# A change to a kernel

A Trainium2 kernel in raw Bass. Each change is traced through the code before it is run; then its result is given, and at the end why.

## The inputs

From the reference program:

~~~python
kernel_name = 'mk_hybrid_d1_jaxref_r4_37da21'
~~~

The reference program's inputs, by name, type and shape:

~~~text
L0_attn_a_x: float32 [2, 2048, 256]
L0_attn_a_Wqkv: float32 [256, 192]
L0_attn_a_Wout: float32 [64, 256]
L0_attn_a_bout: float32 [256]
L0_attn_b_Wq: float32 [256, 256]
L0_attn_b_bq: float32 [256]
L0_attn_b_Wk: float32 [256, 256]
L0_attn_b_bk: float32 [256]
L0_attn_b_Wv: float32 [256, 256]
L0_attn_b_bv: float32 [256]
L0_attn_b_Wo: float32 [256, 256]
L0_attn_b_bo: float32 [256]
L0_ffn_ln_gamma: float32 [256]
L0_ffn_ln_beta: float32 [256]
L0_ffn_abel_w: float32 [256, 256]
L0_ffn_abel_b: float32 [256]
L0_ffn_moe_gate_w: float32 [256, 8]
L0_ffn_moe_gate_b: float32 [8]
L0_ffn_ew1: float32 [8, 256, 512]
L0_ffn_eb1: float32 [8, 512]
L0_ffn_ew2: float32 [8, 512, 256]
L0_ffn_eb2: float32 [8, 256]
L0_ffn_gens: float32 [3, 256, 256]
L0_ffn_gc_w: float32 [512, 1]
L0_ffn_gc_b: float32 [1]
~~~

## The kernel

This version passes the check below. Parts that the changes do not touch are left out, as marked.

~~~python
from collections import namedtuple
from contextlib import ExitStack
import concourse.bass as bass
from concourse import mybir
F32, F32R, BF16, I32 = mybir.dt.float32, mybir.dt.float32r, mybir.dt.bfloat16, mybir.dt.int32
ACT, ALU, AX = mybir.ActivationFunctionType, mybir.AluOpType, mybir.AxisListType
P = 128
EPS = 1e-5
# ... lines 9 to 14 stand in the diff
    HD = d["L0_attn_a_Wout"].shape[0]
    E, _, H = d["L0_ffn_ew1"].shape
    NROT = d["L0_ffn_gens"].shape[0]
    HEADS = 8
    DH = HD // HEADS
    T = B * N
    NT = T // P
    BT = N // P
    KC = C // P
    HC = H // P
    GT = BANK // P
    NG = NT // GT
    SLOTS = 2 * T // P + E - 1
    REGION = T + P
    CW = C + 2
    WORK = 7168
    ROUTE = 669
# ... lines 32 to 37 stand in the diff
            return ctx.enter_context(nc.sbuf_tensor(name, shape, dt))
        taken = []
        def sem(name):
            taken.append(nc.alloc_semaphore(name))
            return taken[-1]
# ... lines 43 to 52 left out
        rows = under("rows", [P, 2, 2, (KC + HC) * P], F32)
# ... lines 54 to 64 left out
        eb1p = sb("eb1p", [2 * QROW + E, H], BF16)
        eb2p = sb("eb2p", [2 * QROW + E, C], BF16)
        abbp = sb("abbp", [2 * QROW + 1, C + E], BF16)
        vbp = sb("vbp", [2 * QROW + 1, C], BF16)
        sel = sb("sel", [2 * QROW + E, E, P], BF16)
        wa_low = under("wa_low", [P, KC * C], F32)
        wa = sb("wa", [P, KC, C])
        wvo_low = under("wvo_low", [P, KC * C], F32)
        wvo = sb("wvo", [P, KC, C])
        qbias = sb("qbias", [P, KC])
        gam = sb("gam", [P, KC])
        ident = sb("ident", [P, P])
# ... lines 77 to 93 left out
        work = sb("work", [P, WORK])
        bank = ctx.enter_context(nc.psum_tensor("bank", [P, 8, BANK], F32))
# ... lines 96 to 103 left out
        x_in = sem("x_in")
        class Arena:
            def __init__(self, flat):
                self.flat, self.at = flat, 0
            def take(self, *shape, dt=F32, rows=P):
                n = 1
                for s in shape:
                    n *= s
                w = n if dt in (F32, I32) else (n + 1) // 2
                v = self.flat[0:rows, self.at:self.at + w]
                self.at += w
                assert self.at <= self.flat.shape[1], self.at
                if dt != F32:
                    v = v.bitcast(dt)
                if len(shape) == 2:
                    v = v.rearrange("p (a b) -> p a b", a=shape[0])
                if len(shape) == 3:
                    v = v.rearrange("p (a b c) -> p a b c", a=shape[0], b=shape[1])
                return v
# ... lines 123 to 134 left out
        def turn_half(pe, n, b):
            e, hs = half(n)
            for c in range(KC):
                for h in range(HH):
                    last = pe.transpose(bank[:, b, (c * HH + h) * P:(c * HH + h + 1) * P],
                                        ew2[:, hs.start + h, e, c * P:(c + 1) * P], ident[:])
# ... lines 141 to 151 left out
        def copy(eng, o, i, scale=1.0):
            return eng.activation(o, i, ACT.Copy, scale=scale)
        def raised(eng, o, i):
            return eng.activation(o, i, ACT.Copy, bias=1.0)
        def weights():
            a = Arena(flat(xh))
# ... lines 158 to 160 left out
            AT = a.take(NROT, KC, C)
            X = a.take(NROT, KC, C)
            eye = a.take(KC, C)
# ... lines 164 to 179 stand in the diff
            p2 = a2.take(H, rows=E, dt=BF16)
            gsum = a2.take(NROT * KC)
            gmx, gall, gtop = a2.take(1), a2.take(1), a2.take(1, rows=1)
            thr = a2.take(24)
            cmp = a2.take(24)
            sf, scf, scale = a2.take(1), a2.take(1), a2.take(1)
            sqi = a2.take(1, dt=I32)
            ki = a2.take(24, dt=I32)
# ... lines 188 to 194 stand in the diff
            dve = sem("dve_order")
            g_mx, g_row, g_top, g_all, A_ok, AT_ps, AT_ok = sem("g_mx"), sem("g_row"), sem("g_top"), sem("g_all"), sem("A_ok"), sem("AT_ps"), sem("AT_ok")
            horner_ps, X_ok, s_ok = sem("horner_ps"), sem("X_ok"), sem("s_ok")
            A2_ps, A2_ok, A3_ps, A3_ok, A3T_ps, A3T_ok = (sem("A2_ps"), sem("A2_ok"), sem("A3_ps"), sem("A3_ok"),
                                                          sem("A3T_ps"), sem("A3T_ok"))
            poly_ok, b_ok = sem("poly_ok"), sem("b_ok")
# ... lines 201 to 212 stand in the diff
                    one = lambda k: d[k].rearrange("(o n) -> o n", o=1)
                    colv = lambda k: d[k].rearrange("(c p) -> p c", p=P)
# ... lines 215 to 227 stand in the diff
                        sp.dma_start(gcw[:, h, :], d["L0_ffn_gc_w"][(1 - h) * C:(2 - h) * C, :].rearrange("n o -> (o n)")
                                     .partition_broadcast(P)).then_inc(w_small, 16)
                    sp.dma_start(gcb[:], d["L0_ffn_gc_b"].partition_broadcast(P)).then_inc(w_small, 16)
                    sp.wait_ge(w_gens, 16)
# ... lines 232 to 234 left out
                                     ).then_inc(x_in, 16)
                    sp.dma_start(wqkv, d["L0_attn_a_Wqkv"].rearrange("(c p) n -> p c n", p=P)).then_inc(x_in, 16)
# ... lines 237 to 244 stand in the diff
                    for c in range(HC):
                        sp.dma_start(ew2[:, c, :, :], d["L0_ffn_ew2"][:, c * P:(c + 1) * P, :].rearrange("e p h -> p e h")
                                     ).then_inc(w_ew, 16)
# ... lines 248 to 251 left out
                def _(pool):
                    n = 0
                    def then(ins):
                        nonlocal n
                        n += 1
                        ins.then_inc(order, 1)
                        pool.wait_ge(order, n)
# ... lines 259 to 266 left out
                    pool.iota(zi, pattern=[[0, 1]], base=2 * T + 2 * P * (DUMPS - 1), channel_multiplier=2).then_inc(iotas, 1)
                    pool.iota(ji, pattern=[[1, SLOTS]], base=0, channel_multiplier=0).then_inc(iotas, 1)
                    then(pool.memset(ident[:], 0.0))
                    select(ident[:], [[-1, P]], 0, 1, ALU.not_equal, 1.0).then_inc(consts, 1)
# ... lines 271 to 282 left out
                    for q in range(3):
                        then(select(sel[:], [[-1, E], [0, P]], -QROW * q, 1, ALU.not_equal, 1.0))
# ... lines 285 to 290 left out
                    for t in (eb1p, eb2p, abbp, vbp):
                        pool.memset(t[:], 0.0).then_inc(consts, 1)
                @block.vector
                def _(v):
                    n = 0
                    def then(ins):
                        nonlocal n
                        n += 1
                        ins.then_inc(dve, 1)
                        v.wait_ge(dve, n)
                    def parts(o, src, width, rows):
                        r, q = rem[0:rows, 0:width], p2[0:rows, 0:width]
                        then(v.tensor_copy(o[0:rows, :], src))
                        then(v.tensor_tensor(r, src, o[0:rows, :], ALU.subtract))
                        then(v.tensor_copy(q, r))
                        then(v.tensor_copy(o[QROW:QROW + rows, :], q))
                        then(v.tensor_tensor(r, r, q, ALU.subtract))
                        return v.tensor_copy(o[2 * QROW:2 * QROW + rows, :], r)
# ... lines 309 to 315 left out
                    v.wait_ge(w_gens, 16)
# ... lines 317 to 338 left out
                    for q, i in enumerate((3, 2, 1, 0)):
                        for m in range(NROT):
                            v.scalar_tensor_tensor(polys[i][:, m], A[:, m], 1.0 / (3 * i + 1), eye, ALU.mult, ALU.add).then_inc(poly_ok, 1)
                        for m in range(NROT):
                            v.wait_ge(poly_ok, NROT * q + m + 1)
# ... lines 344 to 350 stand in the diff
                        v.tensor_copy(driftb[:, c, :], drift[:, c:c + 1].to_broadcast([P, P])).then_inc(drift_ok, 1)
                    v.wait_ge(consts, 12)
                    then(v.tensor_scalar(eb1s, eb1s, 1.0 / C, None, ALU.mult))
                    then(v.tensor_scalar(frow, frow, 1.0 / C, None, ALU.mult))
                    parts(eb1p, eb1s, H, E)
                    parts(abbp, frow, C + E, 1).then_inc(rows_ok, 1)
# ... lines 357 to 371 left out
                    v.tensor_copy(X[:, 0], bank[:, 6, :].rearrange("p (c j) -> p c j", c=KC)).then_inc(rot_ok, 1)
                    v.wait_ge(rot_Y, 2)
                    v.tensor_copy(R, bank[:, 7, :].rearrange("p (c j) -> p c j", c=KC)).then_inc(rot_ok, 1)
# ... lines 375 to 378 left out
                                                   ALU.mult, ALU.add).then_inc(ew1_ok, 1)
                    v.wait_ge(abw_ps, 1)
# ... lines 381 to 390 stand in the diff
                @block.scalar
                def _(act):
                    act.dma_start(gens, d["L0_ffn_gens"].rearrange("m (c p) j -> p m c j", p=P)).then_inc(w_gens, 16)
                    for m in range(NROT):
                        act.wait_ge(AT_ps, m + 1)
                        copy(act, AT[:, m], bank[:, m, :].rearrange("p (c j) -> p c j", c=KC)).then_inc(AT_ok, 1)
                    for m in range(NROT):
                        act.wait_ge(A3_ps, m + 1)
                        copy(act, A3[:, m], bank[:, m, :].rearrange("p (c j) -> p c j", c=KC)).then_inc(A3_ok, 1)
                    for m in range(NROT):
                        act.wait_ge(A3T_ps, m + 1)
                        copy(act, AT[:, m], bank[:, NROT + m, :].rearrange("p (c j) -> p c j", c=KC)).then_inc(A3T_ok, 1)
                    act.wait_ge(s_ok, 1)
                    s = act.value_load(sqi[0:1, 0:1], min_val=1, max_val=24)
                    with act.Fori(0, s) as i:
                        for m in range(NROT):
                            act.wait_ge(sq_T, i * NROT + (m + 1))
                            copy(act, AT[:, m], bank[:, m, :].rearrange("p (c j) -> p c j", c=KC)).then_inc(ET_ok, 1)
# ... lines 409 to 420 stand in the diff
                def _(pe):
                    def transposed(b, src, m):
                        for kc in range(KC):
                            for ic in range(KC):
                                last = pe.transpose(bank[:, b, kc * C + ic * P:kc * C + (ic + 1) * P],
                                                    src[:, ic, kc * P:(kc + 1) * P], ident[:])
                        return last
                    def product(b, leftT, right):
                        for rc in range(KC):
                            for kc in range(KC):
                                last = pe.matmul(bank[:, b, rc * C:(rc + 1) * C], leftT[:, kc, rc * P:(rc + 1) * P],
                                                 right[:, kc, :], start=(kc == 0), stop=(kc == KC - 1))
                        return last
                    pe.wait_ge(consts, 2)
                    pe.wait_ge(g_mx, 1)
                    pe.transpose(bank[0:1, 7, 0:P], gmx, ident[:]).then_inc(g_row, 1)
# ... lines 437 to 441 left out
                    for m in range(NROT):
                        pe.wait_ge(AT_ok, m + 1)
                        product(NROT + m, AT[:, m], A[:, m]).then_inc(A2_ps, 1)
                    for m in range(NROT):
                        pe.wait_ge(A2_ok, m + 1)
                        product(m, AT[:, m], A2[:, m]).then_inc(A3_ps, 1)
# ... lines 448 to 450 left out
                    for q in range(POLY - 1):
                        for m in range(NROT):
                            pe.wait_ge(A3T_ok, m + 1)
                            pe.wait_ge(X_ok, NROT * q + m + 1)
                            product(m, AT[:, m], X[:, m]).then_inc(horner_ps, 1)
# ... lines 456 to 458 left out
                    with pe.Fori(0, s) as i:
# ... lines 460 to 462 left out
                        for m in range(NROT):
                            pe.wait_ge(ET_ok, i * NROT + (m + 1))
                            product(NROT + m, AT[:, m], X[:, m]).then_inc(sq_Y, 1)
# ... lines 466 to 468 left out
                    product(6, AT[:, 0], X[:, 1]).then_inc(rot_Y, 1)
                    pe.wait_ge(rot_ok, 1)
                    transposed(0, X[:, 0], 0).then_inc(rot_T, 1)
                    pe.wait_ge(rot_TS, 2)
                    product(7, AT[:, 0], X[:, 2]).then_inc(rot_Y, 1)
                    pe.wait_ge(w_small, 16 * 14)
                    pe.wait_ge(w_ew, 16 * (KC + HC))
                    pe.wait_ge(drift_ok, KC)
                    pe.wait_ge(rows_ok, 1)
                    for e in range(E):
                        if e >= 2:
# ... lines 480 to 482 left out
                        pe.matmul(bank[:, 3 + e % 2, :], sel[:, e, :], eb1p[:], start=False, stop=True).then_inc(ew1_ps, 1)
                    pe.wait_ge(rot_ok, 2)
# ... lines 485 to 505 stand in the diff
                    pe.wait_ge(eb2_TS, 1)
                    for c in range(KC):
                        last = pe.matmul(bank[0:E, 2, 0:C], eb2T[:, c, :], R[:, c, :], start=(c == 0), stop=(c == KC - 1))
                    last.then_inc(eb2_Y, 1)
# ... lines 510 to 515 stand in the diff
                self.st = [arena.take(GT, 6) for _ in range(2)]
                self.sum = [arena.take(GT) for _ in range(ring)]
                self.dif, self.m2, self.var = arena.take(GT), arena.take(GT), arena.take(GT)
# ... lines 519 to 521 left out
                self.stats_ok, self.sums_ok = sem(name + "_stats"), sem(name + "_sums")
                self.var_ok, self.arg_ok, self.root_ok = sem(name + "_var"), sem(name + "_arg"), sem(name + "_root")
            def statistics(self, v, n, tiles):
# ... lines 525 to 530 left out
                v.tensor_tensor(dif, st[:, :, 1], st[:, :, 4], ALU.subtract).then_inc(self.sums_ok, 1)
# ... lines 532 to 539 left out
            def roots(self, pool, n, many=1):
                u = n % self.ring
                at = slice(u * 2 * GT, (u + many) * 2 * GT)
                pool.wait_ge(self.arg_ok, 2 * (n + many))
                pool.tensor_tensor(self.roots_[:, at], self.args[:, at], mhalf[:, 0:1].to_broadcast([P, many * 2 * GT]), ALU.pow).then_inc(self.root_ok, 1)
        class Order:
            def __init__(self, name):
                self.semaphore, self.count = sem(name), 0
            def count_one(self, ins):
                self.count += 1
                ins.then_inc(self.semaphore, 1)
            def settle(self, eng):
                eng.wait_ge(self.semaphore, self.count)
        qT = work[0:HD + 1, 0:T]
        route = Arena(work[:, WORK - ROUTE:WORK])
# ... lines 555 to 562 left out
        att_ps, x1_ok = sem("attended"), sem("x1")
        first_small = Arena(work[:, T + 2 * KC * BANK:WORK - ROUTE])
# ... lines 565 to 582 left out
        def context():
# ... lines 584 to 592 left out
            nb_ok, ln_ok, lnT_ps, lnT_ok = sem("a_nb"), sem("a_ln"), sem("a_lnT_ps"), sem("a_lnT")
            kvq_ps, vq_ok, kmax_ok, ksh_ok = sem("a_kvq_ps"), sem("a_vq"), sem("a_kmax"), sem("a_kshift")
            kexp_ok, ksum_ok, k_ok, ctx_ps = sem("a_kexp"), sem("a_ksum"), sem("a_k"), sem("a_ctx_ps")
            cm_ok, m_ps, ones_ok, m_ok = sem("a_cm"), sem("a_m_ps"), sem("a_ones"), sem("a_m")
# ... lines 597 to 600 left out
            fold_T, fold_TS, fold_Y, fold_ok = sem("fold_T"), sem("fold_TS"), sem("fold_Y"), sem("fold_ok")
# ... lines 602 to 604 left out
            high1_ok, rest1_ok, ew1_ok, rest2_ok = sem("high1"), sem("rest1"), sem("ew1"), sem("rest2")
            st_high = sem("high2_stored")
            st1 = [sem(f"low1_stored{k}") for k in range(2)]
            st2 = [sem(f"low2_stored{k}") for k in range(4)]
# ... lines 609 to 611 left out
            with nc.Block() as block:
# ... lines 613 to 629 left out
                def _(pool):
                    pool.memset(work[HD:HD + 1, 0:T], 1.0).then_inc(ones_ok, 1)
# ... lines 632 to 636 left out
                def _(v):
# ... lines 638 to 640 left out
                    def rest_first(e):
                        v.wait_ge(high1_ok, KC * (e + 1))
                        after(v, st1[e % 2], 16 * (e // 2))
                        for c in range(KC):
                            v.tensor_tensor(rest1[e % 2][:, c], ew1[:, c, e, :], high1[e % 2][:, c], ALU.subtract).then_inc(rest1_ok, 1)
                    def rest_second(n):
# ... lines 647 to 649 left out
                        v.tensor_tensor(rest2[n % 4], bank[:, FY[n % 2], :].rearrange("p (h c) -> p h c", h=HH), ew2[:, hs, e, :],
                                        ALU.subtract).then_inc(rest2_ok, 1)
# ... lines 652 to 692 left out
                def _(act):
                    def turn(n):
                        act.wait_ge(fold_T, n + 1)
                        after(act, fold_Y, n - 1)
                        copy(act, ew2T[n % 2].rearrange("p c h -> p (c h)"), bank[:, 2, :]).then_inc(fold_TS, 1)
                    def high_first(e, o, signal):
                        for c in range(KC):
                            copy(act, f32r(o[:, c]), ew1[:, c, e, :]).then_inc(signal, 1)
                    def folded(n):
                        e, hs = half(n)
                        act.wait_ge(fold_Y, n + 1)
                        copy(act, f32r(ew2[:, hs, e, :]), bank[:, FY[n % 2], :].rearrange("p (h c) -> p h c", h=HH)).then_inc(fold_ok, 1)
                    def mixed(b):
                        act.wait_ge(m_ps, b + 1)
                        copy(act, ctxm[0:HD, b, :], mix(b), HD ** -0.5).then_inc(m_ok, 1)
                    for g in range(NG + 1):
                        if g < NG:
# ... lines 710 to 712 left out
                            copy(act, lnT[u].rearrange("p c n -> p (c n)"), psum(0, 2)).then_inc(lnT_ok, 1)
# ... lines 714 to 718 left out
                        if g >= 1:
# ... lines 720 to 722 left out
                            copy(act, qT[0:HD, h * BANK:(h + 1) * BANK], bank[0:HD, 5, :]).then_inc(vq_ok, 1)
                            act.wait_ge(ksh_ok, h + 1)
                            copy(act, vs[u], bank[:, 4, :].rearrange("p (t x) -> p t x", t=GT)[:, :, HD:2 * HD]).then_inc(vq_ok, 1)
# ... lines 726 to 733 left out
                def _(pe):
# ... lines 735 to 741 left out
                    def product(b):
                        pe.wait_ge(cm_ok, b + 1)
                        pe.matmul(mix(b), cm[b], wout[:], start=True, stop=True, skip_group_check=True).then_inc(m_ps, 1)
                    for g in range(NG + 2):
# ... lines 746 to 776 left out
                        if g >= 2:
# ... lines 778 to 783 left out
                            for t in range(GT):
                                last = pe.matmul(bank[0:HD, 6, b * HD:(b + 1) * HD], vs[u][:, t, :],
                                                 ks[u].rearrange("p (t h) e -> p t (h e)", t=GT)[:, t, :],
                                                 start=(h % GB == 0 and t == 0), stop=(h % GB == GB - 1 and t == GT - 1), skip_group_check=True)
                            last.then_inc(ctx_ps, 1)
                    product(1)
                    pe.wait_ge(vq_ok, 2 * NG)
                    attend(pe, 1)
        def mixture(r):
            at = T if r == 0 else T - 2 * KC * BANK
            xT = Arena(work[:, at:at + 2 * KC * BANK])
            xT = [xT.take(KC, BANK) for _ in range(2)]
            bias = Arena(work[:, at:at + E * C]).take(E, C)
            a = first_small if r == 0 else Arena(work[:, SMALL:WORK - ROUTE])
# ... lines 798 to 808 left out
            rt = Arena(work[:, 0:T if r == 0 else at])
            prod = rt.take(C, dt=BF16)
            ones, total = rt.take(NT), rt.take(E)
            done = rt.take(E, dt=I32)
            z, gate, shut = ([rt.take(GT) for _ in range(2)] for _ in range(3))
            zz, gw2 = ([rt.take(GT, 2) for _ in range(2)] for _ in range(2))
            BYP = GT - 1
            dg = Arena(work[:, T - 2 * 3 * BYP * P:T])
# ... lines 817 to 826 stand in the diff
            x = Arena(flat(xh))
            x.take(2 * 2 * (KC + HC) * P)
            xr = [x.take(CW) for _ in range(RING)]
            xrT = [rows[:, u, :, 0:KC * P] for u in range(2)]
            hid = [x.take(H) for _ in range(2)]
            hidT = [rows[:, u, :, KC * P:] for u in range(2)]
# ... lines 833 to 836 left out
            assert RING == DUMPS
# ... lines 838 to 840 left out
            cb = Arena(flat(xh))
            res = [cb.take(GT, 2 * CW).rearrange("p t (k c) -> p t k c", k=2) for _ in range(RING)]
            s = lambda name: sem(f"m{r}_" + name)
# ... lines 844 to 849 left out
            cnt_ok, rank_ps, pos_ok, slot_ok, rows_ok = (s("cnt"), s("rank_ps"), s("pos"), s("slot"), s("rows"))
# ... lines 851 to 879 left out
            assert GT == 4
# ... lines 881 to 921 left out
            def then(v, ins):
                order.count_one(ins)
                order.settle(v)
# ... lines 925 to 931 left out
            def choose(v, g):
# ... lines 933 to 942 left out
                v.tensor_tensor(dtop[:, tiles(g)], m2, m1, ALU.subtract).then_inc(d_ok, 1)
# ... lines 944 to 965 left out
            def vector(v):
# ... lines 967 to 972 left out
                def rest_late(n):
# ... lines 974 to 976 left out
                    v.tensor_tensor(late_rest[n % 2], bank[:, fold_bank(n), :].rearrange("p (h c) -> p h c", h=HH), ew2[:, hs, e, :],
                                    ALU.subtract).then_inc(rest_ok, 1)
# ... lines 979 to 1025 left out
                v.tensor_copy(trow, row).then_inc(tables_ok, 1)
# ... lines 1027 to 1038 left out
                def copy_x(j, k, turn):
# ... lines 1040 to 1042 left out
                    v.scalar_tensor_tensor(f32r(q[:, 1]), bank[:, k % 2, 0:C], 1.0, q[:, 0], ALU.add, ALU.subtract).then_inc(xrT_ok, 1)
# ... lines 1044 to 1064 left out
                def step(j, k, turn):
# ... lines 1066 to 1070 left out
                    v.tensor_tensor(f32r(q[:, 1]), bank[:, 4 + k % 2, :], q[:, 0], ALU.subtract).then_inc(hidT_ok, 1)
# ... lines 1072 to 1082 left out
                small = order.count_one
# ... lines 1084 to 1090 left out
                def last_tile(g, k):
                    if 0 <= g < NG:
# ... lines 1093 to 1096 left out
                        part = (shut[g % 2][:, t:t + 1], gw2[g % 2][:, t, 0:1], gw2[g % 2][:, t, 1:2])[k]
                        src = (ab[:, g * GT + t, :], q[:, t, 0, 0:C], q[:, t, 1, 0:C])[k]
                        v.scalar_tensor_tensor(o, src, part, o, ALU.mult, ALU.add).then_inc(last_ok, 1)
# ... lines 1100 to 1126 left out
            def gpsimd(pool):
# ... lines 1128 to 1143 left out
                def fetch(j):
                    at = pool.value_load(trow[0:1, j:j + 1], min_val=0, max_val=E * REGION)
                    pool.dma_start(xr[j % RING], xg[bass.ds(at, P), :]).then_inc(x_ld[j % RING], 16)
# ... lines 1147 to 1156 left out
            def sync(sp):
# ... lines 1158 to 1177 left out
                assert E == NG
# ... lines 1179 to 1197 left out
                for e in range(E):
                    at = sp.value_load(tails[0:1, e:e + 1], min_val=e * REGION, max_val=e * REGION + T)
                    sp.dma_start(xg[bass.ds(at, P), :], zero[:]).then_inc(padded, 16)
# ... lines 1201 to 1209 left out
                for e in range(LOWS, E):
                    fetch_weights(e)
                    if r == 0:
# ... lines 1213 to 1218 stand in the diff
                    else:
                        sp.wait_ge(dn_ps, out_past + SLOTS)
# ... lines 1221 to 1228 left out
                y = yg[0:2 * T, :].rearrange("(t p k) c -> p t (k c)", p=P, k=2)
# ... lines 1230 to 1248 left out
            def logits_first(act, g):
                act.wait_ge(lg_ps, g + 1)
                after(act, slot_ok, g - 1)
                copy(act, lg[g % 2], ranks).then_inc(lg_ok, 1)
            def scalar(act):
                def turned_late(n):
                    act.wait_ge(fold_T, n + 1)
                    after(act, fold_Y, n)
                    copy(act, late_T.rearrange("p c h -> p (c h)"), bank[:, 0, :]).then_inc(fold_TS, 1)
                def folded_late(n):
                    e, hs = half(FOLDS + n)
                    act.wait_ge(fold_Y, n + 1)
                    copy(act, f32r(ew2[:, hs, e, :]), bank[:, fold_bank(n), :].rearrange("p (h c) -> p h c", h=HH)).then_inc(fold_ok, 1)
                for p in range(NG + 1):
# ... lines 1263 to 1267 left out
                    if p < NG and g >= EARLY_GROUPS:
# ... lines 1269 to 1271 left out
                        copy(act, lg[g % 2], logits).then_inc(lg_ok, 1)
# ... lines 1273 to 1283 left out
                copy(act, bias.rearrange("p e c -> p (e c)"), psum(2, 4)).then_inc(bias_ok, 1)
# ... lines 1285 to 1292 left out
                def step(j, k, turn):
# ... lines 1294 to 1300 left out
                    copy(act, f32r(hidT[k % 2][:, 0]), bank[:, 4 + k % 2, :]).then_inc(hhigh_ok, 1)
                high_x(0, 0)
                over_tiles(act, step)
                for g in range(NG) if r == 1 else ():
# ... lines 1305 to 1307 left out
                    for t in range(BYP):
                        after(act, mix_ps, 2 * (g - 2) + t // HALF + 1)
                        parts = (gw2[g % 2][:, t, 0:1], gw2[g % 2][:, t, 1:2], shut[g % 2][:, t:t + 1])
# ... lines 1311 to 1341 left out
            def rank(pe, g):
# ... lines 1343 to 1349 left out
                pe.matmul(o, onesb[:], run[g % 2].unsqueeze(1).to_broadcast([P, GT, E]), start=False, stop=False,
                          skip_group_check=True)
# ... lines 1352 to 1507 left out
        def attention(after_it):
# ... lines 1509 to 1531 left out
            y_ld = [sem(f"b_results_loaded{k}") for k in range(3)]
            z_ok, ez_ok, gate_ok, x2_ok = sem("b_z"), sem("b_ez"), sem("b_gate"), sem("b_x2")
            nb_ok, ln_ok, lnT_ps = sem("b_nb"), sem("b_ln"), sem("b_lnT_ps")
            whigh_ok, wlow_ok = sem("b_whigh"), sem("b_wlow")
            khigh_ok, klow_ok, qhigh_ok, vhigh_ok, phigh_ok = (sem("b_khigh"), sem("b_klow"), sem("b_qhigh"), sem("b_vhigh"),
                                                               sem("b_phigh"))
            q_ps, v_ps, q_ok, v_ok = sem("b_q_ps"), sem("b_v_ps"), sem("b_q"), sem("b_v")
            sc_ps, max_ok, exp_ok = sem("b_sc_ps"), sem("b_max"), sem("b_exp")
            pT_ps, pT_ok, pv_ok, inv_ok, x3_ok = sem("b_pT_ps"), sem("b_pT"), sem("b_pv"), sem("b_inv"), sem("b_x3")
# ... lines 1541 to 1544 left out
            at = {x: k for k, x in enumerate(chunks)}
# ... lines 1546 to 1570 left out
            def sync(sp):
                y = yg[0:2 * T, :].rearrange("(t p k) c -> p t (k c)", p=P, k=2)
                for g in range(NG):
                    k = place(g)
                    if g >= 3:
                        sp.wait_ge(x2_ok, 3 * GT * (1 if g == 3 else g))
                    sp.dma_start(y_at[k].rearrange("p t k c -> p t (k c)"), y[:, tiles(g), :]).then_inc(y_ld[k], 16)
                    sp.dma_start(ab_at[k].rearrange("p t c -> p (t c)"), ab_out[g]).then_inc(y_ld[k], 16)
                for k, many in enumerate((NG - 2, 1, 1)):
                    sp.wait_ge(y_ld[k], 32 * many)
# ... lines 1581 to 1583 left out
            def vector(v):
                small = order.count_one
# ... lines 1586 to 1606 left out
                def gather(g, half):
# ... lines 1608 to 1610 left out
                    for k in range(3):
                        for m, t in enumerate(some):
# ... lines 1613 to 1615 left out
                            src, part = ((a[:, t, :], shut[:, t:t + 1]), (y[:, t, 0, 0:C], gw2[:, t, 0:1]),
                                         (y[:, t, 1, 0:C], gw2[:, t, 1:2]))[k]
                            v.scalar_tensor_tensor(o, src, part, o, ALU.mult, ALU.add).then_inc(x2_ok, 1)
# ... lines 1619 to 1630 left out
                def low_keys(g, c):
                    l = g % GB
                    v.wait_ge(khigh_ok, KC * g + c + 1)
                    v.tensor_tensor(f32r(keys[:, l, 1, c]), bank[:, key_bank(g, c), :], keys[:, l, 0, c], ALU.subtract).then_inc(klow_ok, 1)
                def low_queries(g, j):
                    v.wait_ge(qhigh_ok, KC * g + j + 1)
                    v.scalar_tensor_tensor(f32r(queries[:, QUERIES, 1, j]), bank[:, query_bank(g, j), :], qbias[:, j:j + 1], queries[:, QUERIES, 0, j],
                                           ALU.add, ALU.subtract).then_inc(q_ok, 1)
                def low_values(g, h):
                    l, ts = g % GB, slice(h * GT // 2, (h + 1) * GT // 2)
                    v.wait_ge(vhigh_ok, 2 * g + h + 1)
                    v.tensor_tensor(f32r(values[:, l, 1, ts, :].rearrange("p t c -> p (t c)")), bank[:, value_bank(g, h), :],
                                    values[:, l, 0, ts, :].rearrange("p t c -> p (t c)"), ALU.subtract).then_inc(v_ok, 1)
                def low_shares(n, some):
                    for c in range(n % BT // GT + 1)[some]:
                        k, wd = at[n, c], blocks(n, c) * P
                        v.wait_ge(phigh_ok, k + 1)
                        after(v, pv_ok, k - 1)
                        v.tensor_tensor(f32r(shares[:, k % 2, 1, 0:wd]), bank[:, 4 + k % 2, 0:wd], shares[:, k % 2, 0, 0:wd],
                                        ALU.subtract).then_inc(pT_ok, 1)
# ... lines 1651 to 1655 left out
                def finish(n):
                    i = n % BT
                    v.wait_ge(exp_ok, n + 1)
                    v.reciprocal(rinv[:, i:i + 1], rsum[:, i:i + 1]).then_inc(inv_ok, 1)
                    v.wait_ge(inv_ok, n + 1)
# ... lines 1661 to 1666 stand in the diff
                gate_in(0)
                gate_out(0)
                gather(0, 0)
# ... lines 1670 to 1683 left out
                for n in range(NR + 1):
# ... lines 1685 to 1697 left out
                    elif n < NR:
# ... lines 1699 to 1712 left out
                        if n >= 1:
                            low_shares(n - 1, slice(2, None))
                            if n == NR - 1:
                                v.wait_ge(pT_ps, at[n - 1, (n - 1) % BT // GT] + 1)
# ... lines 1717 to 1743 left out
            def scalar(act):
# ... lines 1745 to 1747 left out
                def high_keys(g, c):
                    act.wait_ge(lnT_ps, KC * g + c + 1)
                    copy(act, f32r(keys[:, g % GB, 0, c]), bank[:, key_bank(g, c), :]).then_inc(khigh_ok, 1)
                def high_queries(g, j):
                    act.wait_ge(q_ps, KC * g + j + 1)
                    act.activation(f32r(queries[:, QUERIES, 0, j]), bank[:, query_bank(g, j), :], ACT.Identity,
                                   bias=qbias[:, j:j + 1]).then_inc(qhigh_ok, 1)
                def high_values(g, h):
                    act.wait_ge(v_ps, 2 * g + h + 1)
                    copy(act, f32r(values[:, g % GB, 0, h * GT // 2:(h + 1) * GT // 2, :].rearrange("p t c -> p (t c)")),
                         bank[:, value_bank(g, h), :]).then_inc(vhigh_ok, 1)
                def high_shares(n, some):
                    for c in range(n % BT // GT + 1)[some]:
                        k = at[n, c]
# ... lines 1762 to 1764 left out
                        copy(act, f32r(shares[:, k % 2, 0, 0:wd]), bank[:, 4 + k % 2, 0:wd]).then_inc(phigh_ok, 1)
                def exponential(n):
                    i = n % BT
                    act.wait_ge(max_ok, n + 1)
                    after(act, pv_ok, weighed(n - 1))
# ... lines 1770 to 1781 stand in the diff
                    high_values(0, h)
                for n in range(NR + 1):
# ... lines 1784 to 1821 left out
            def tensor(pe):
                def split(o, left, right, start, stop):
                    for q, (x, y) in enumerate(((0, 0), (0, 1), (1, 0))):
                        last = pe.matmul(o, f32r(left(x)), f32r(right(y)), start=(start and q == 0), stop=(stop and q == 2),
                                         skip_group_check=True)
                    return last
                def key_part(g, c):
# ... lines 1829 to 1833 left out
                    for t in range(GT):
                        last = pe.transpose(bank[:, key_bank(g, c), t * P:(t + 1) * P], ln[:, t, c * P:(c + 1) * P], ident[:])
# ... lines 1836 to 1847 left out
                def value_part(g, h):
# ... lines 1849 to 1852 left out
                    for t in range(h * GT // 2, (h + 1) * GT // 2):
# ... lines 1854 to 1857 left out
                        last = pe.matmul(o, onesb[0:2 * QROW + 1, :], vbp[:], start=False, stop=True, skip_group_check=True)
                    last.then_inc(v_ps, 1)
                def scores(n):
# ... lines 1861 to 1869 left out
                    last = pe.matmul(bank[:, i // GT, (i % GT) * P:(i % GT + 1) * P], identb[:], causal[:],
                                     start=False, stop=True, skip_group_check=True)
                    last.then_inc(sc_ps, 1)
                def turn(n, c):
                    k = at[n, c]
                    after(pe, pT_ok, k - 1)
                    for q in range(blocks(n, c)):
                        last = pe.transpose(bank[:, 4 + k % 2, q * P:(q + 1) * P],
                                            prob[n % 2][:, (c * GT + q) * P:(c * GT + q + 1) * P], ident[:])
                    last.then_inc(pT_ps, 1)
                def weigh(n, c):
                    i, k = n % BT, at[n, c]
# ... lines 1882 to 1890 left out
                def weigh_row(n):
                    turned = n % BT // GT + 1
                    for c in range(turned):
# ... lines 1894 to 1903 stand in the diff
                    g, q = ahead(n)
                    early = n - EARLY_FROM if EARLY_FROM <= n < EARLY_FROM + EARLY else None
# ... lines 1906 to 1947 left out
        weights()
        context()
        release(shared)
# ... lines 1951 to 1956 stand in the diff
            @block.sync
            def _(sp):
# ... lines 1959 to 1981 left out
_INS = ["L0_attn_a_x", "L0_attn_a_Wqkv", "L0_attn_a_Wout", "L0_attn_a_bout", "L0_attn_b_Wq", "L0_attn_b_bq",
        "L0_attn_b_Wk", "L0_attn_b_bk", "L0_attn_b_Wv", "L0_attn_b_bv", "L0_attn_b_Wo", "L0_attn_b_bo",
        "L0_ffn_ln_gamma", "L0_ffn_ln_beta", "L0_ffn_abel_w", "L0_ffn_abel_b", "L0_ffn_moe_gate_w",
        "L0_ffn_moe_gate_b", "L0_ffn_ew1", "L0_ffn_eb1", "L0_ffn_ew2", "L0_ffn_eb2", "L0_ffn_gens", "L0_ffn_gc_w",
# ... lines 1986 to 2002 left out
~~~

## The check

Each version is built for the chip and then run in the instruction-level simulator with its race detector on. The run must end, and the outputs must be finite and agree with the reference within bounds. A version can fail by a data race, a semaphore race, a deadlock, NaN or inf, wrong values, a read of memory that it has not written, or a refusal by the build. The simulator fills memory that was never written with NaN and refuses most reads of bytes that still belong to an earlier tile.

## Change 1, to the kernel above

~~~diff
--- before.py
+++ after.py
@@ -9,6 +9,7 @@
 BANK = 512
 LOWEST = -3.0e38
 Early = namedtuple("Early", "first_rows rows_of choose locate turn raise_ residual route logits rank turn_rows")
+Projections = namedtuple("Projections", "sync vector scalar tensor biases")
 Stage = namedtuple("Stage", "sync gpsimd vector scalar tensor norm statistics early")
 def build(nc, d, out):
     B, N, C = d["L0_attn_a_x"].shape
@@ -32,6 +33,7 @@
     SMALL = 5632
     QROW = 32
     DUMPS = 4
+    TABLES_AT, LATE_AT = 512, T - 2304
     ctx = ExitStack()
     with ctx:
         def sb(name, shape, dt=F32):
@@ -164,16 +166,12 @@
             w = work[:]
             a2 = Arena(w)
             a3 = Arena(flat(ab)[:, NT * C // 2:])
-            w4 = [a3.take(KC, C) for _ in range(4)]
-            woT = a2.take(KC, C)
             bet = a2.take(KC)
             drift = a2.take(KC)
             driftb = a2.take(KC, P)
-            bqc, bvc = a2.take(KC), a2.take(KC)
             eb2s = a2.take(C, rows=E)
             eb2T = a2.take(KC, E)
             eb1s = a2.take(H, rows=E)
-            row = a2.take(2, C, rows=1)
             frow = a2.take(C + E, rows=1)
             rem = a2.take(H, rows=E)
             rem2 = a2.take(C, rows=E)
@@ -188,7 +186,7 @@
             ei, bi = a2.take(E, dt=I32), a2.take(E, dt=I32)
             ti, ri, zi = a2.take(NT, dt=I32), a2.take(NT, dt=I32), a2.take(1, dt=I32)
             ji = a2.take(SLOTS, dt=I32)
-            w_small, w_ew, w_gens, w_proj = sem("w_small"), sem("w_ew"), sem("w_gens"), sem("w_proj")
+            w_small, w_ew, w_gens = sem("w_small"), sem("w_ew"), sem("w_gens")
             zero_ok, zeroed = sem("zero_ok"), sem("blank_tile")
             consts, iotas, order = sem("consts"), sem("iotas"), sem("pool_order")
             drift_ok, ew1_ps, ew1_ok, abw_ps, rows_ok = sem("drift"), sem("ew1_ps"), sem("ew1_centred"), sem("abw_ps"), sem("bias_rows")
@@ -201,12 +199,12 @@
             sq_T, ET_ok, sq_Y = sem("sq_T"), sem("ET_ok"), sem("sq_Y")
             rot_T, rot_TS, rot_Y, rot_ok = sem("rot_T"), sem("rot_TS"), sem("rot_Y"), sem("rot_ok")
             eb2_T, eb2_TS, eb2_Y = sem("eb2_T"), sem("eb2_TS"), sem("eb2_Y")
-            at_ps, at_ok, vb_ok = sem("at_ps"), sem("at_ok"), sem("vb_ok")
             POLY = 4
             polys = [A, a2.take(NROT, KC, C), a2.take(NROT, KC, C), X]
             A3 = a3.take(NROT, KC, C)
             A2 = gens
             ratio = [1.0 / ((3 * i + 1) * (3 * i + 2) * (3 * i + 3)) for i in range(POLY)]
+            SMALL_LOADS = 11
             with nc.Block() as block:
                 @block.sync
                 def _(sp):
@@ -215,13 +213,11 @@
                     chunked = lambda k: d[k].rearrange("(c p) n -> p c n", p=P)
                     small = [
                         (gam[:], colv("L0_ffn_ln_gamma")), (bet, colv("L0_ffn_ln_beta")),
-                        (bqc, colv("L0_attn_b_bq")), (bvc, colv("L0_attn_b_bv")),
                         (abw[:, :, 0:C], chunked("L0_ffn_abel_w")), (abw[:, :, C:], chunked("L0_ffn_moe_gate_w")),
                         (eb1s, d["L0_ffn_eb1"]), (eb2s, d["L0_ffn_eb2"]),
-                        (frow[:, 0:C], one("L0_ffn_abel_b")), (row[:, 0, :], one("L0_attn_b_bo")),
-                        (frow[:, C:], one("L0_ffn_moe_gate_b")),
+                        (frow[:, 0:C], one("L0_ffn_abel_b")), (frow[:, C:], one("L0_ffn_moe_gate_b")),
                     ]
-                    assert len(small) == 11
+                    assert len(small) + 3 == SMALL_LOADS
                     for o, i in small:
                         sp.dma_start(o, i, allow_slow_non_contiguous=True).then_inc(w_small, 16)
                     for h in range(2):
@@ -237,8 +233,6 @@
                     sp.dma_start(wout[:], d["L0_attn_a_Wout"]).then_inc(x_in, 16)
                     for b in range(B):
                         sp.dma_start(ctxm[HD:HD + 1, b, :], d["L0_attn_a_bout"].rearrange("(o n) -> o n", o=1)).then_inc(x_in, 16)
-                    for o, k in zip(w4, "qkvo"):
-                        sp.dma_start(o, d[f"L0_attn_b_W{k}"].rearrange("(c p) n -> p c n", p=P)).then_inc(w_proj, 16)
                     for c in range(KC):
                         sp.dma_start(ew1[:, c, :, :], d["L0_ffn_ew1"][:, c * P:(c + 1) * P, :].rearrange("e p h -> p e h")
                                      ).then_inc(w_ew, 16)
@@ -344,7 +338,7 @@
                             last = v.scalar_tensor_tensor(polys[i][:, m], A2[:, m], 1.0 / ((3 * i + 1) * (3 * i + 2)), polys[i][:, m],
                                                           ALU.mult, ALU.add)
                             last.then_inc(X_ok if i == 3 else b_ok, 1)
-                    v.wait_ge(w_small, 16 * 14)
+                    v.wait_ge(w_small, 16 * SMALL_LOADS)
                     then(v.tensor_tensor(drift, bet, gam[:], ALU.subtract))
                     then(v.tensor_scalar(drift, drift, 1.0 / C, None, ALU.mult))
                     for c in range(KC):
@@ -381,10 +375,6 @@
                     for c in range(KC):
                         v.scalar_tensor_tensor(abw[:, c], abw[:, c], gam[:, c:c + 1], bank[:, 7, 0:C + E],
                                                ALU.mult, ALU.add)
-                    v.wait_ge(at_ps, 4)
-                    then(v.tensor_tensor(row[:, 1, :], row[:, 0, :], bank[0:1, 5, 0:C], ALU.add))
-                    then(parts(vbp, row[:, 1, :], C, 1))
-                    v.tensor_scalar(qbias[:], bank[:, 6, 0:KC], C ** -0.5, None, ALU.mult).then_inc(vb_ok, 1)
                     v.wait_ge(eb2_Y, 1)
                     then(v.tensor_copy(rem2[0:E, :], bank[0:E, 2, 0:C]))
                     parts(eb2p, rem2[0:E, :], C, E)
@@ -409,12 +399,6 @@
                     for q in range(2):
                         act.wait_ge(rot_T, q + 1)
                         copy(act, AT[:, 0], bank[:, 0, :].rearrange("p (c j) -> p c j", c=KC)).then_inc(rot_TS, 1)
-                    act.wait_ge(at_ps, 1)
-                    copy(act, wa[:], bank[:, 0, :].rearrange("p (c j) -> p c j", c=KC), C ** -0.5).then_inc(at_ok, 1)
-                    act.wait_ge(at_ps, 2)
-                    copy(act, woT, bank[:, 1, :].rearrange("p (c j) -> p c j", c=KC)).then_inc(at_ok, 1)
-                    act.wait_ge(at_ps, 3)
-                    copy(act, wvo[:], bank[:, 2, :].rearrange("p (c j) -> p c j", c=KC)).then_inc(at_ok, 1)
                     act.wait_ge(eb2_T, 1)
                     copy(act, eb2T, bank[:, 0, 0:KC * E].rearrange("p (c e) -> p c e", c=KC)).then_inc(eb2_TS, 1)
                 @block.tensor
@@ -485,21 +469,6 @@
                     for c in range(KC):
                         pe.matmul(bank[:, 7, 0:C + E], driftb[:, c, :], abw[:, c, :], start=(c == 0), stop=False)
                     pe.matmul(bank[:, 7, 0:C + E], onesb[0:2 * QROW + 1, :], abbp[:], start=False, stop=True).then_inc(abw_ps, 1)
-                    pe.wait_ge(w_proj, 16 * 4)
-                    wq, wk, wv, wo = w4
-                    product(0, wq, wk).then_inc(at_ps, 1)
-                    transposed(1, wo, 0).then_inc(at_ps, 1)
-                    pe.wait_ge(at_ok, 2)
-                    product(2, wv, woT).then_inc(at_ps, 1)
-                    for c in range(KC):
-                        pe.matmul(bank[0:1, 5, 0:C], bvc[:, c:c + 1], woT[:, c, :], start=(c == 0), stop=(c == KC - 1))
-                    for j in range(KC):
-                        for c in range(KC):
-                            last = pe.matmul(bank[:, 6, j:j + 1], wk[:, c, j * P:(j + 1) * P], bqc[:, c:c + 1],
-                                             start=(j == 0 and c == 0), stop=(c == KC - 1), skip_group_check=True)
-                    last.then_inc(at_ps, 1)
-                    pe.wait_ge(rot_ok, 2)
-                    pe.wait_ge(at_ok, 3)
                     for c in range(KC):
                         last = pe.transpose(bank[:, 0, c * E:(c + 1) * E], eb2s[:, c * P:(c + 1) * P], ident[0:E, 0:E])
                     last.then_inc(eb2_T, 1)
@@ -510,6 +479,70 @@
         def after(eng, semaphore, value):
             if not isinstance(value, int) or value >= 1:
                 eng.wait_ge(semaphore, value)
+        def projections():
+            a = Arena(work[:, LATE_AT:T])
+            wq, wk, wv, wo = (a.take(KC, C) for _ in range(4))
+            b = Arena(work[:, TABLES_AT:LATE_AT])
+            bqc, bvc = b.take(KC), b.take(KC)
+            bo, row, rem = b.take(C, rows=1), b.take(C, rows=1), b.take(C, rows=1)
+            part = b.take(C, rows=1, dt=BF16)
+            woT = wvo
+            w_proj, at_ps, at_ok, vb_ok = sem("w_proj"), sem("at_ps"), sem("at_ok"), sem("vb_ok")
+            LOADS = 7
+            def sync(sp):
+                colv = lambda k: d[k].rearrange("(c p) -> p c", p=P)
+                for o, k in zip((wq, wk, wv, wo), "qkvo"):
+                    sp.dma_start(o, d[f"L0_attn_b_W{k}"].rearrange("(c p) n -> p c n", p=P)).then_inc(w_proj, 16)
+                sp.dma_start(bqc, colv("L0_attn_b_bq"), allow_slow_non_contiguous=True).then_inc(w_proj, 16)
+                sp.dma_start(bvc, colv("L0_attn_b_bv"), allow_slow_non_contiguous=True).then_inc(w_proj, 16)
+                sp.dma_start(bo, d["L0_attn_b_bo"].rearrange("(o n) -> o n", o=1)).then_inc(w_proj, 16)
+            def vector(v):
+                def then(ins):
+                    order.count_one(ins)
+                    order.settle(v)
+                v.wait_ge(at_ps, 4)
+                v.tensor_scalar(qbias[:], bank[:, 5, 0:KC], C ** -0.5, None, ALU.mult).then_inc(vb_ok, 1)
+                then(v.tensor_tensor(row, bo, bank[0:1, 4, 0:C], ALU.add))
+                then(v.tensor_copy(vbp[0:1, :], row))
+                then(v.tensor_tensor(rem, row, vbp[0:1, :], ALU.subtract))
+                then(v.tensor_copy(part, rem))
+                then(v.tensor_copy(vbp[QROW:QROW + 1, :], part))
+                then(v.tensor_tensor(rem, rem, part, ALU.subtract))
+                v.tensor_copy(vbp[2 * QROW:2 * QROW + 1, :], rem).then_inc(vb_ok, 1)
+                v.wait_ge(vb_ok, 2)
+            def scalar(act):
+                square = lambda b: bank[:, b, :].rearrange("p (c j) -> p c j", c=KC)
+                act.wait_ge(at_ps, 1)
+                copy(act, woT[:], square(1)).then_inc(at_ok, 1)
+                act.wait_ge(at_ps, 2)
+                copy(act, wa[:], square(0), C ** -0.5).then_inc(at_ok, 1)
+                act.wait_ge(at_ps, 4)
+                copy(act, wvo[:], square(2)).then_inc(at_ok, 1)
+                act.wait_ge(at_ok, 3)
+            def tensor(pe):
+                def product(b, leftT, right):
+                    for rc in range(KC):
+                        for kc in range(KC):
+                            last = pe.matmul(bank[:, b, rc * C:(rc + 1) * C], leftT[:, kc, rc * P:(rc + 1) * P],
+                                             right[:, kc, :], start=(kc == 0), stop=(kc == KC - 1))
+                    return last
+                pe.wait_ge(w_proj, 16 * LOADS)
+                for kc in range(KC):
+                    for ic in range(KC):
+                        last = pe.transpose(bank[:, 1, kc * C + ic * P:kc * C + (ic + 1) * P],
+                                            wo[:, ic, kc * P:(kc + 1) * P], ident[:])
+                last.then_inc(at_ps, 1)
+                product(0, wq, wk).then_inc(at_ps, 1)
+                for j in range(KC):
+                    for c in range(KC):
+                        pe.matmul(bank[:, 5, j:j + 1], wk[:, c, j * P:(j + 1) * P], bqc[:, c:c + 1],
+                                  start=(j == 0 and c == 0), stop=(c == KC - 1), skip_group_check=True)
+                pe.wait_ge(at_ok, 1)
+                product(2, wv, woT).then_inc(at_ps, 1)
+                for c in range(KC):
+                    last = pe.matmul(bank[0:1, 4, 0:C], bvc[:, c:c + 1], woT[:, c, :], start=(c == 0), stop=(c == KC - 1))
+                last.then_inc(at_ps, 1)
+            return Projections(sync, vector, scalar, tensor, vb_ok)
         class Norm:
             def __init__(self, name, arena, ring=2):
                 self.ring = ring
@@ -817,10 +850,11 @@
             assert rt.at <= T - 2 * 3 * BYP * P
             dg = [dg.take(3 * BYP, P) for _ in range(2)]
             ntile, tincl, ends = rt.take(E), rt.take(E), rt.take(E)
+            assert rt.at <= TABLES_AT
             cmpn, cmpt, weight = rt.take(E, NT), rt.take(SLOTS, E - 1), rt.take(SLOTS, E - 1)
             tf, row, used = rt.take(SLOTS), rt.take(SLOTS), rt.take(SLOTS)
-            late = Arena(work[:, T - 2304:T])
-            assert rt.at <= T - 2304 or r == 1
+            late = Arena(work[:, LATE_AT:T])
+            assert rt.at <= LATE_AT or r == 1
             late_R, late_T = late.take(KC, C), late.take(KC, HH * P)
             late_rest = [late.take(HH, C) for _ in range(2)]
             RING = 4
@@ -1213,6 +1247,8 @@
                         spill_dense(e)
                         sp.wait_ge(fold_ok, LATE_FOLDS)
                         sp.dma_start(high2[e].rearrange("p (h c) -> p h c", h=HC), ew2[:, :, e, :]).then_inc(late_high, 16)
+                if r == 0:
+                    prepared.sync(sp)
                 for g in range(LOWS):
                     if g + LOWS < E - 1:
                         sp.wait_ge(dn_ps, sp.value_load(done[0:1, g + LOWS:g + LOWS + 1], min_val=out_past, max_val=out_past + SLOTS))
@@ -1661,6 +1697,7 @@
                     v.wait_ge(pv_ok, weighed(n + 1))
                     v.scalar_tensor_tensor(xs[:, n, :], bank[:, 6, n % 2 * C:(n % 2 + 1) * C], rinv[:, i:i + 1], xs[:, n, :],
                                            ALU.mult, ALU.add).then_inc(x3_ok, 1)
+                prepared.vector(v)
                 for q in (WA, WVO):
                     v.wait_ge(whigh_ok, q + 1)
                     v.tensor_tensor(f32r(wlow[q][:]), flat(weights_in[q]), whigh[:, WHIGH + q], ALU.subtract).then_inc(wlow_ok, 1)
@@ -1770,12 +1807,14 @@
                     after(act, inv_ok, n - BT + 1)
                     act.activation(prob[n % 2][:, 0:(i + 1) * P], psum(0, 4)[:, 0:(i + 1) * P], ACT.Exp,
                                    bias=nmax[:, i:i + 1], accum_out=rsum[:, i:i + 1]).then_inc(exp_ok, 1)
+                prepared.scalar(act)
                 for q in (WA, WVO):
                     copy(act, f32r(whigh[:, WHIGH + q]), flat(weights_in[q])).then_inc(whigh_ok, 1)
                 open_gate(0)
                 open_gate(1)
                 for c in range(KC):
                     high_keys(0, c)
+                act.wait_ge(prepared.biases, 1)
                 for j in range(KC):
                     high_queries(0, j)
                 for h in range(2):
@@ -1894,10 +1933,12 @@
                         weigh(n, c)
                         if c + 2 < turned:
                             turn(n, c + 2)
+                prepared.tensor(pe)
                 for c in range(KC):
                     key_part(0, c)
                 for j in range(KC):
                     query_part(0, j)
+                pe.wait_ge(prepared.biases, 2)
                 for h in range(2):
                     value_part(0, h)
                 for n in range(NR + 1):
@@ -1951,6 +1992,7 @@
         order = Order("v_order")
         loop_sems = {x: sem("loop_" + x) for x in ("spot", "back", "zy", "y", "xrT_ps", "xhigh", "xrT", "up_ps", "hid", "hidT_ps", "hhigh",
                                                    "hidT", "down_ps")}
+        prepared = projections()
         first, last = mixture(0), mixture(1)
         middle = attention(last)
         with nc.Block() as block:
~~~

### Trace

1. Hunks in order.
 - `Projections` tuple is added; `TABLES_AT, LATE_AT = 512, T - 2304`.
 - `weights()` loses `w4`, `woT`, `bqc`, `bvc`, `row` from its arenas, and the semaphores `w_proj`, `at_ps`, `at_ok`, `vb_ok`.
 - The small list drops three loads; `SMALL_LOADS = 11`; the projection loads go; the vector wait becomes `16 * SMALL_LOADS`.
 - Vector, scalar and tensor projection work is removed from `weights()`, with the waits `rot_ok >= 2` and `at_ok >= 3` before the eb2 transposes.
 - `projections()` is added: operands in `work[:, LATE_AT:T]` and `work[:, 512:LATE_AT]`; banks 0, 1, 2, 4, 5; semaphores `w_proj`, `at_ps`, `at_ok`, `vb_ok`.
 - `mixture` gets an assert on `rt.at <= TABLES_AT`.
 - `mixture(0).sync` calls `prepared.sync(sp)` after the weight loop, before the `LOWS` loop.
 - `attention` calls the vector, scalar and tensor parts at its start, with `prepared.biases` waits.
 - `prepared = projections()` is built before the mixtures.

2. Small loads: three metadata loads plus the list. The new list holds gam, bet, two abw, eb1s, eb2s and two frow, which is 8. The assert `len(small) + 3 == SMALL_LOADS` gives 11. The old list had 11 and the wait was 14, so the three extra loads are two `gcw` and one `gcb`.

3. Who else waits on `w_small`? The tensor stream prints `pe.wait_ge(w_small, 16 * 14)` just after `product(7, AT[:, 0], X[:, 2])`. Does the diff change it? The tensor hunk begins at line 485, after this line. The only replaced wait is the vector one, following `last.then_inc(X_ok if i == 3 else b_ok, 1)`. The printed kernel marks the tensor wait as outside the diff, between left-out lines 466 to 468 and 480 to 482, so it remains in the new version.

4. The value reached is counted. Increments on `w_small`: 8 from the loop, 2 from `for h in range(2)`, 1 from `gcb`. Total 11 × 16 = 176. The tensor wait asks for 16 × 14 = 224. Could another left-out increment supply 48? In the passing code the vector wait was also 16 × 14, and 11 + 2 + 1 = 14 exactly filled it. The left-out lines of the sync stream, 232 to 234, end in a `x_in` increment, and 248 to 251 follow the `w_ew` loads. The assert's own arithmetic, `len(small) + 3 == SMALL_LOADS`, agrees with 11 being all. An extra three increments in unseen lines are not indicated, and the diff adds none.

5. Consequence for TensorE. It stops at `w_small >= 224` with the semaphore at 176. Everything after that in its stream is not issued: the ew1 matmuls with `ew1_ps`, the `abw_ps` matmul, and `eb2_T`. Vector waits on `abw_ps >= 1` and then `eb2_Y >= 1`; scalar waits on `eb2_T >= 1`. The block cannot end, and the blocks after it never begin. This happens on every schedule.

6. The remaining places. In `weights()`, removing `rot_ok >= 2` before the eb2 transposes: another `pe.wait_ge(rot_ok, 2)` is printed before the abw matmuls, so R is still ordered. Bank 0, written by the eb2 transposes, was last read by the scalar copy for `rot_TS`, and PE waited for `rot_TS >= 2`. Bank 2 for `eb2_Y` is not in the ew1 banks 3 and 4. Its last earlier reader is the squaring work, before the rotations. These close.

7. Does `woT = wvo` conflict in `projections()`? Scalar writes `woT[:]` from bank 1, then PE waits `at_ok >= 1` and reads it in `product(2, wv, woT)` and in the `bvc` matmuls. The overwrite `copy(act, wvo[:], square(2))` waits for `at_ps >= 4`. The increments on `at_ps` are the transpose 1, product(0) 2, product(2) 3, bias row 4. So the last reader has finished when the overwrite begins. The reads of `woT` after its write are settled.

8. Bank 5 and bank 4. The qbias matmuls into bank 5 carry no increment, but matmuls complete in program order, so `at_ps >= 4` covers them. Vector reads bank 5 and bank 4 after 4; scalar reads bank 2 after 4. The banks differ. PE then waits on nothing before `key_part(0, c)`, whose banks are in left-out code, so a clash there stays undecided.

9. Loads in `prepared.sync(sp)`: 7 DMAs give 112, and `pe.wait_ge(w_proj, 16 * LOADS)` asks for 112. The vector read of `bo` is behind `at_ps >= 4`, which is behind that wait. Space: `a.take(KC, C)` four times needs 4·KC·C columns, and `late` puts R, T and two rests there. With bank-wide square products, KC·C = 512, so 2048 ≤ 2304 holds. Are the late buffers free when the loads overwrite them? The sync stream has waited `fold_ok >= LATE_FOLDS` in the `r == 0` branch, which implies the last fold's matmul read its operands. Whether every `late_rest` reader has finished is in left-out lines. The tables between 512 and `LATE_AT` (`cmpt`, `weight`, `tf`, `row`, `used`) are finished once `trow` is copied, which precedes the per-slot work; `done` lies below 512 by the new assert.

10. Partition starts in the vector part, 0, 32 and 64 on `vbp`, follow `QROW = 32`; the writes match the old `parts`. The vector order count uses `order`, each `then` settling before the next, and `v.wait_ge(vb_ok, 2)` is met by its two increments. Scalar's wait `biases >= 1` is met by the qbias instruction, which comes first in vector order.

11. Weighing: the relocation itself looks consistent in the printed lines, with the reuse of the late region the least visible part. The fault ranked first is the unreduced `pe.wait_ge(w_small, 16 * 14)` in the tensor stream of `weights()`: 224 is asked, 176 is the most that arrives. It is certain on every schedule and lies in the first block, ahead of any possible race in `mixture` or `attention`. The forecast is a hang with TensorE waiting on `w_small`, and Vector and Scalar behind it.

Verdict before the run: it deadlocks (chance of passing: 4 in 100).

### Result

The version deadlocked.

~~~text
DeadlockException: Deadlock detected!
simulate(): machine quiescent with 18 timeline(s) still parked — deadlock:
  core 0 I-317: parked on SemWait { wait: SyncWait { sync_type: semaphore, id: 117, ant_name: Some("ew1_ps"), wait_mode: sem_ge_imm, wait_value: Some(1), wait_reg: None }, receive_overhead_ns: 7 }
  core 0 I-414: parked on SemWait { wait: SyncWait { sync_type: semaphore, id: 147, ant_name: Some("eb2_T"), wait_mode: sem_ge_imm, wait_value: Some(1), wait_reg: None }, receive_overhead_ns: 8 }
  core 0 I-623: parked on SemWait { wait: SyncWait { sync_type: semaphore, id: 108, ant_name: Some("w_small"), wait_mode: sem_ge_imm, wait_value: Some(224), wait_reg: None }, receive_overhead_ns: 12 }
[cut]
~~~

## Trying a fix

Steps 3 to 5 of the trace found this fault. The message's I-623, parked on `w_small` at 224, is the tensor wait `16 * 14`, while 11 loads give 176. I-317 on `ew1_ps` and I-414 on `eb2_T` wait for TensorE work behind it. The message is cut after these three.

~~~diff
--- before.py
+++ after.py
@@ -456,5 +456,5 @@
                     pe.wait_ge(rot_TS, 2)
                     product(7, AT[:, 0], X[:, 2]).then_inc(rot_Y, 1)
-                    pe.wait_ge(w_small, 16 * 14)
+                    pe.wait_ge(w_small, 16 * SMALL_LOADS)
                     pe.wait_ge(w_ew, 16 * (KC + HC))
                     pe.wait_ge(drift_ok, KC)
~~~

With 8 listed loads, two `gcw` and one `gcb`, the wait now asks for 176, which arrives, so TensorE goes on to `ew1_ps` and `eb2_T`. The hang hid everything later: the reuse of the late region and of the tables below it by the seven loads, the banks of `key_part` beside the copies of `projections()`, and the tables under 512 columns. Those rest partly on left-out lines, so a race there remains possible. Chance of passing: 66 in 100.

The patched version passed the check.

The run confirms that 11 loads meet the tensor wait and that no second fault shows in the simulator; the patched version was not run on a chip. The patch cures the fault and gives up nothing. The forecast counts "the tables under 512 columns" among what the hang hid, but `assert rt.at <= TABLES_AT` is tested while the kernel is built, so it had already held.

## Why change 1 failed

The rule that decides the case comes from the code: a greater-or-equal wait ends only if the increments add up to at least its value. Before the change, 11 listed loads, two `gcw` and one `gcb` made the 14 that both waits asked for. The repaired line still waits for every small load, so no check is silenced.

A chip would hang as well (not run): the page "Debugging Trainium Hangs" in the Trainium skill lists unsatisfiable semaphore waits as a cause of kernel hangs.

The trace in hindsight. Steps 3 to 5 decided it.

Step 5 is incomplete: "Vector waits on `abw_ps >= 1`" passes over an earlier stop. The message shows a wait parked on `ew1_ps` at 1, likely the vector stream's; `abw_ps` comes later.

Step 4 excluded further increments in left-out lines by inference; the deadlock at 224 and the pass at 176 bear it out. Steps 6 and 9 rested partly on left-out lines, for bank 2's last reader and for when the tables and late buffers are free. Step 8 left the banks of `key_part` open. The deadlock says nothing about these; in the patched version the check found no fault there, in the simulator only.

To carry over. When a change adds or removes instructions that increment a shared semaphore, recount the increments and compare the total with every wait on that semaphore in every engine's stream, including waits that the diff leaves untouched.
